# A change to a kernel

A Trainium2 kernel in raw Bass for eight cores. Each change is traced through the code before it is run; then its result is given, and at the end why.

## The inputs

From the reference program:

~~~python
kernel_name = 'mk_macaron_d1_jaxref_r8_aea259'
_drawn_inputs = setup_inputs
def setup_inputs(seed: int=0):
    np.random.seed(seed)
    _w = jnp.asarray
    def _L0_attn_setup():
        import jax, jax.numpy as jnp
        import numpy as np
        NUM_HEADS = 16
        key = jax.random.key(seed)
        ks = jax.random.split(key, 11)
        B, S, D = (4, 128, 128)
        M = 128
        hd = D // NUM_HEADS
        s = 0.02
        return {'x': jax.random.normal(ks[0], (B, S, D), jnp.float32), 'Wq': jax.random.normal(ks[1], (D, D), jnp.float32) * s, 'bq': jax.random.normal(ks[2], (D,), jnp.float32) * s, 'Wk': jax.random.normal(ks[3], (D, D), jnp.float32) * s, 'bk': jax.random.normal(ks[4], (D,), jnp.float32) * s, 'Wv': jax.random.normal(ks[5], (D, D), jnp.float32) * s, 'bv': jax.random.normal(ks[6], (D,), jnp.float32) * s, 'Wo': jax.random.normal(ks[7], (D, D), jnp.float32) * s, 'bo': jax.random.normal(ks[8], (D,), jnp.float32) * s, 'rel_k': jax.random.normal(ks[9], (2 * M + 1, hd), jnp.float32), 'rel_v': jax.random.normal(ks[10], (2 * M + 1, hd), jnp.float32)}
    _L0_attn_in = _L0_attn_setup()
    def _L0_ffn_setup():
        import jax, jax.numpy as jnp
        import numpy as np
        HIDDEN = 128
        INTER = 512
        key = jax.random.key(seed)
        k1, k2, k3, k4, k5 = jax.random.split(key, 5)
        hidden_states = jax.random.normal(k1, (4, 256, HIDDEN), dtype=jnp.float32)
        W1 = jax.random.normal(k2, (HIDDEN, INTER), dtype=jnp.float32) * (1.0 / np.sqrt(HIDDEN))
        b1 = jax.random.normal(k3, (INTER,), dtype=jnp.float32) * 0.02
        W2 = jax.random.normal(k4, (INTER, HIDDEN), dtype=jnp.float32) * (1.0 / np.sqrt(INTER))
        b2 = jax.random.normal(k5, (HIDDEN,), dtype=jnp.float32) * 0.02
        return {'hidden_states': hidden_states, 'W1': W1, 'b1': b1, 'W2': W2, 'b2': b2}
    _L0_ffn_in = _L0_ffn_setup()
    _d = {'L0_attn_x': _L0_attn_in['x'], 'L0_attn_Wq': _L0_attn_in['Wq'], 'L0_attn_bq': _L0_attn_in['bq'], 'L0_attn_Wk': _L0_attn_in['Wk'], 'L0_attn_bk': _L0_attn_in['bk'], 'L0_attn_Wv': _L0_attn_in['Wv'], 'L0_attn_bv': _L0_attn_in['bv'], 'L0_attn_Wo': _L0_attn_in['Wo'], 'L0_attn_bo': _L0_attn_in['bo'], 'L0_attn_rel_k': _L0_attn_in['rel_k'], 'L0_attn_rel_v': _L0_attn_in['rel_v'], 'L0_ffn_W1': _L0_ffn_in['W1'], 'L0_ffn_b1': _L0_ffn_in['b1'], 'L0_ffn_W2': _L0_ffn_in['W2'], 'L0_ffn_b2': _L0_ffn_in['b2']}
    _x0 = _d['L0_attn_x']
    _d['L0_attn_x'] = jax.random.normal(jax.random.fold_in(jax.random.key(seed), 1), (8, 512, 128), dtype=_x0.dtype)
    del _x0
    return _d
def setup_inputs(seed=0):
    import zlib
    import numpy as np
    out = dict(_drawn_inputs(seed))
    spreads = {}
    factors = {'L0_attn_Wq': 6.465,
     'L0_attn_bq': 8.0,
     'L0_attn_Wk': 8.0,
     'L0_attn_bk': 8.0,
     'L0_attn_Wv': 7.096,
     'L0_attn_bv': 8.0,
     'L0_attn_bo': 3.181,
     'L0_attn_rel_k': 5.117,
     'L0_ffn_b1': 5.104,
     'L0_ffn_b2': 3.433}
    for name, (base, spread) in spreads.items():
        noise = np.random.default_rng([zlib.crc32(name.encode()), seed]).standard_normal(out[name].shape)
        drawn = base * np.exp(spread * noise) if base else spread * noise
        out[name] = jnp.asarray(drawn.astype(out[name].dtype))
    for name, factor in factors.items():
        out[name] = (out[name] * factor).astype(out[name].dtype)
    return out
~~~

## The kernel

This version passes the check below. Parts that the changes do not touch are left out, as marked.

~~~python
from contextlib import ExitStack
import numpy as np
import concourse.bass as bass
from concourse import mybir
F32 = mybir.dt.float32
BF16 = mybir.dt.bfloat16
ALU = mybir.AluOpType
ACT = mybir.ActivationFunctionType
AX = mybir.AxisListType.X
CORES = 8
P = 128
S, D = 512, 128
H, HD = 16, 8
INTER = 512
REL = 128
NC = S // P
UQ = 32
UPG = P // UQ
UNITS = S // UQ
COLS = H * UQ
HALF_S = S // 2
EPS = 1e-5
SCALE = float(HD) ** -0.5
PAIRS = [(0, 0), (0, 1), (0, 2), (1, 0), (1, 1), (1, 2), (2, 0), (2, 1)]
PARTS = 3
NP = len(PAIRS)
Q_ROWS = [slice(0, 3), slice(3, 6), slice(6, 8)]
HALF = NP * HD
TR0, TRW = 512, 1024
NEARW = 2 * REL + 1
TV0 = 2 * P - 1
TVW = 3 * P
QUAD = 4
TILES = P // (QUAD * HD)
ROWQ = QUAD * TILES
SUM_ROW = 3 * HD
W_BUFS = 3
WARM_NORM, WARM_SPLIT, WARM_END = 3, 3, 2
def seat(h):
    return (h // 3, h % 3, 0) if h < 12 else (h - 12, 0, 1)
BY_QUADRANT = sorted(range(H), key=lambda h: (seat(h)[2], seat(h)[1], seat(h)[0]))
def small_constants():
    p = np.arange(P)
    ident = np.eye(P, dtype=np.float32)
# ... lines 45 to 67 left out
CW = small_constants().shape[1]
C_PART, C_OWN = P, P + PARTS
C_GATHER = C_OWN + 2 * QUAD
C_SEL = C_GATHER + 2 * (P + H)
SEL_K, SEL_R, SEL_N = 0, 6, 18
def build(nc, x, wqT, wkT, wvT, woT, bq, bk, bv, bo, relk_rows, relv_ext, w1, b1, w2, b2, cst, stk, out):
    with ExitStack() as ctx:
        def sb(name, shape, dt=F32):
            return ctx.enter_context(nc.sbuf_tensor(name, shape, dt))
        def ps(name, shape):
            return ctx.enter_context(nc.psum_tensor(name, shape, F32))
        def sem(name):
            return ctx.enter_context(nc.semaphore(name))
        stack_q = nc.dram_tensor("stack_q", (3, H, HD, NP, S), BF16).ap()
        w1_sb = sb("w1_sb", [P, INTER])
        w2_sb = sb("w2_sb", [P, NC, D])
        wq_sb, wk_sb, wv_sb, wo_sb = (sb(n, [P, D]) for n in ("wq_sb", "wk_sb", "wv_sb", "wo_sb"))
# ... lines 85 to 90 left out
        ident = cst_sb[:, 0:P]
# ... lines 92 to 100 left out
        x1 = sb("x1", [P, NC, D])
        xn3 = sb("xn3", [P, D])
        st4, mv4, rstd4 = sb("st4", [P, NC, 6]), sb("mv4", [P, NC, 2]), sb("rstd4", [P, NC])
# ... lines 104 to 116 left out
        mx = [sb(f"mx{i}", [P, COLS]) for i in range(2)]
        top = [sb(f"top{i}", [P, UPG]) for i in range(2)]
        mb = [sb(f"mb{i}", [P, COLS]) for i in range(2)]
        rown = sb("rown", [P, H, HALF])
        o_sb = sb("o_sb", [P, 2, P])
        rden, att, attT = sb("rden", [P, H]), sb("att", [P, P]), sb("attT", [P, P])
        xn4 = [w[0][:, 0, NC * i:NC * i + NC, :] for i in range(2)]
        xnT = [w[0][:, 1, 0:NC, :].rearrange("p m t -> p (m t)"), xn2T[:]]
        hT = w[0][:, 3].rearrange("p (i m) t -> p i (m t)", m=NC)
        def room(buf, sizes):
            flat, at = w[buf][:].rearrange("p c h q -> p (c h q)"), np.cumsum([0] + sizes)
            return [flat[:, int(a):int(z)] for a, z in zip(at, at[1:])]
        x_in, xb, relk_f, relk_rest, relk_mix, relk_part, kp, k_rest = room(
            1, [S, S, NEARW, NEARW, NEARW, NEARW, PARTS * S // 2, S])
        x_in, xb = (t.rearrange("p (c d) -> p c d", c=NC) for t in (x_in, xb))
# ... lines 132 to 135 left out
        ps_s = ps("ps_s", [P, NC * COLS])
        ps_x = ps("ps_x", [P, 4 * 512])
        ps_m = ps_x[:, 0:512]
        ps_r = ps_x[:, 512:1024]
        def ps_o(G):
            return ps_x[:, 1024:1536] if G < NC - 1 else ps_s[:, 3 * COLS:4 * COLS]
        def post(G, i, n=P):
            if G == NC - 1:
                bank = (ps_s[:, 2 * COLS:3 * COLS], ps_s[:, 0:COLS], ps_s[:, COLS:2 * COLS], ps_m)[i]
                return bank[:, 0:n]
            return ps_x[:, 1536 + P * i:1536 + P * i + n]
        x_loaded, cst_loaded, up_loaded, down_loaded = sem("x_loaded"), sem("cst_loaded"), sem("up_loaded"), sem("down_loaded")
        qkv_loaded, stk_loaded, relk_loaded = sem("qkv_loaded"), sem("stk_loaded"), sem("relk_loaded")
        late_loaded, tv_loaded = sem("late_loaded"), sem("tv_loaded")
        zeros_set, halves_set, zeroed, qeo_zeroed = sem("zeros_set"), sem("halves_set"), sem("zeroed"), sem("qeo_zeroed")
        ones_set, seats_set = sem("ones_set"), sem("seats_set")
        stats, var_made, rstds, xn_made = sem("stats"), sem("var_made"), sem("rstds"), sem("xn_made")
        transposed, xnT_made = sem("transposed"), sem("xnT_made")
        up_done, relu_done, down_done = sem("up_done"), sem("relu_done"), sem("down_done")
        half_made, xb_made, x1_made, x1_biased = sem("half_made"), sem("xb_made"), sem("x1_made"), sem("x1_biased")
        q_done, k_done, later_q_done, v_done = sem("q_done"), sem("k_done"), sem("later_q_done"), sem("v_done")
        k_part, q_part = [[sem(f"{n}_part{i}") for i in range(PARTS)] for n in "kq"]
        k_left, q_left, later_q, later_q_left = sem("k_left"), sem("q_left"), sem("later_q"), sem("later_q_left")
        q_low, even_odd = sem("q_low"), [sem("even_odd1"), sem("even_odd2")]
        tr_step = sem("tr_step")
# ... lines 161 to 180 left out
        x_t = x.rearrange("(t p) d -> p t d", p=P)
# ... lines 182 to 189 left out
        N_LATE = len(late_loads) + NC
        def at_least(e, s, n):
            if n > 0:
                e.wait_ge(s, n)
        def lay_values(n):
            src, dst = ps_o(0).rearrange("p (c h d) -> p c h d", c=NC, d=HD), (v_pad, v_far)[n]
            for place in range(4):
                lo, hi, step = (place, 12, 3) if place < 3 else (12, H, 1)
                c0 = HD * (place % 3)
                yield dst[:, :, lo:hi:step, c0:c0 + HD], src[:, :, lo:hi:step, :]
        LAST_HALVES = [slice(NC // 2, NC), slice(0, NC // 2)]
        CHUNK_HALVES = [((0, 1), (2, 3))] * (NC - 1) + [((2, 3), (0, 1))]
        LATER = [slice(P, 2 * P), slice(2 * P, S)]
        N_STORED = 16 * 3 * PARTS
# ... lines 204 to 211 left out
        K_SHARE = [4, 6]
        def cast_keys(copy, share, hf):
            pairs = (slice(0, K_SHARE[hf]), slice(K_SHARE[hf], H // 2))[share]
            bank = (ps_s, ps_x)[hf].rearrange("p (a s) -> p a s", s=HALF_S)
            return copy(k2[:, pairs, HALF_S * hf:HALF_S * (hf + 1)], bank[:, pairs])
        def load_queries(sp, g, pause=False):
            q = slice(P * g, P * g + P)
            for hp in range(2):
                rows = slice(HALF * hp, HALF * hp + HALF)
                if pause and hp:
                    sp.wait_ge(scored, NC * (UPG * (g - 1) + 1) + 2)
                sp.dma_start(qh[rows, g % 2].rearrange("r (a hp) q -> r hp a q", hp=2)[:, hp],
                             stack_q[0].rearrange("(a hp) d c s -> hp (d c) a s", hp=2)[hp][:, :, q]
                             ).then_inc(q_ready[g], 16)
                if pause:
                    sp.wait_ge(scored, NC * (UPG * (g - 1) + hp) + NC)
                sp.dma_start(qq[rows, g % 2], stack_q[1 + hp].rearrange("h d c s -> (d c) h s")[:, :, q]
                             ).then_inc(q_ready[g], 16)
        block = ctx.enter_context(nc.Block())
        @block.sync
        def _(sp):
            sp.dma_start(x_in, x_t).then_inc(x_loaded, 16)
            for loads, loaded in ((cst_loads, cst_loaded), (up_loads, up_loaded), (relk_loads, relk_loaded), (down_loads, down_loaded),
                                  ([(stk_f, stk)], stk_loaded), (qkv_loads, qkv_loaded), (tv_loads, tv_loaded), (late_loads, late_loaded)):
                for dst, src in loads:
                    sp.dma_start(dst, src).then_inc(loaded, 16)
            for c in range(NC):
                sp.dma_start(relv_far[:, c, :],
                             bass.AP(relv_ext.tensor, c // 2 * 2 * TV0 * HD, [[0, P], [1, HD]])).then_inc(late_loaded, 16)
            for n, cols in enumerate(LATER):
                for i, pairs in enumerate(Q_ROWS):
                    sp.wait_ge(even_odd[n], 2 * (i + 1))
                    for k, src in enumerate((qp, qe, qo)):
                        sp.dma_start(stack_q[k].rearrange("h d c s -> (h d) c s")[:, pairs, cols],
                                     src[:, i:i + 1, cols].to_broadcast([P, len(range(NP)[pairs]), cols.stop - cols.start])
                                     ).then_inc(q_stored, 16)
                if n == 0:
                    sp.wait_ge(q_stored, N_STORED)
                    load_queries(sp, 1)
            sp.wait_ge(q_stored, 2 * N_STORED)
            for g in range(2, NC):
                sp.wait_ge(scored, NC * UPG * (g - 1))
                load_queries(sp, g, pause=g == NC - 1)
            for G in range(NC):
                sp.wait_ge(fin_made, G + 1)
                sp.dma_start(out_t[G], out_sb[G][:]).then_inc(out_stored, 16)
            sp.wait_ge(out_stored, 16 * NC)
        @block.tensor
        def _(pe):
            def transpose_half(i, hf):
                for m in (2 * hf, 2 * hf + 1):
                    pe.wait_ge(xn_made, NC * i + m + 1)
                    bank = ps_s[:, HALF_S * hf:HALF_S * hf + HALF_S] if i else ps_x[:, 512 * hf:512 * hf + HALF_S]
                    mm = pe.transpose(bank[:, P * (m % 2):P * (m % 2) + P], xn4[i][:, m, :], ident)
                mm.then_inc(transposed, 1)
            def warm(n, bank):
                for _ in range(n):
                    pe.matmul(bank, zeros[:, 0:P], zeros[:], start=True, stop=True)
            def stack_queries(i):
                pe.wait_ge(q_part[i], 1)
                for beta in range(4):
                    for b in range(4):
                        mm = pe.matmul(ps_x[:, 512 * b + P * beta:512 * b + P * beta + P],
                                       stk_bf[32 * b:32 * b + 32, SEL_R + PARTS * beta + i, :], qp[32 * b:32 * b + 32, i, 0:P],
                                       start=(i == 0 and beta == 0), stop=(i == PARTS - 1 and beta == 3), skip_group_check=True)
                if i == PARTS - 1:
                    mm.then_inc(q_stacked, 1)
            def stack_keys(hf):
                for i in range(PARTS):
                    pe.wait_ge(k_part[i], hf + 1)
                    for al in range(2):
                        for b in range(4):
                            mm = pe.matmul((ps_s, ps_x)[hf][:, 512 * b + HALF_S * al:512 * b + HALF_S * (al + 1)],
                                           stk_bf[32 * b:32 * b + 32, SEL_K + PARTS * al + i, :],
                                           kp[32 * b:32 * b + 32, i, HALF_S * hf:HALF_S * (hf + 1)],
                                           start=(i == 0 and al == 0), stop=(i == PARTS - 1 and al == 1), skip_group_check=True)
                mm.then_inc(k_stacked, 1)
            def project_later_queries():
                pe.matmul(ps_r[:, 0:HALF_S], wq_sb[:], xnT[1][:, HALF_S:S], start=True, stop=True).then_inc(later_q_done, 1)
            def project_value_bias():
                pe.wait_ge(late_loaded, 16 * N_LATE)
                pe.matmul(ps_s[:, S:S + P], bv_sb[:].to_broadcast([P, P]), wo_sb[:],
                          start=True, stop=True).then_inc(bias_row_done, 1)
            def project_values():
                for c in range(NC):
                    mm = pe.matmul(ps_o(0)[:, P * c:P * c + P], xnT[1][:, P * c:P * c + P], wv_sb[:], start=True, stop=True)
                mm.then_inc(v_done, 1)
# ... lines 299 to 322 left out
            def turn(u):
                pe.wait_ge(maxed, u + 1)
                at_least(pe, max_copied, u)
                for b in range(UPG):
                    mm = pe.transpose(ps_m[:, P * b:P * b + P], mx[u % 2][:, P * b:P * b + P], ident)
                mm.then_inc(max_turned, 1)
            def spread_max(u):
                pe.wait_ge(top_made, u + 1)
                for b in range(UPG):
                    mm = pe.transpose(ps_m[:, P * b:P * b + P], top[u % 2][:, b:b + 1].to_broadcast([P, P]), ident)
                mm.then_inc(max_known, 1)
# ... lines 334 to 391 left out
            def turn_attention(G):
                pe.wait_ge(att_made, G + 1)
                pe.transpose(post(G, 2), att[:], ident).then_inc(att_turned, 1)
            def project(G):
                pe.wait_ge(attT_made, G + 1)
                pe.matmul(post(G, 0), attT[:], wo_sb[:], start=True, stop=True).then_inc(projected, 1)
            def transpose_x2(G):
                pe.wait_ge(xn3_made, G + 1)
                pe.transpose(post(G, 0), xn3[:], ident).then_inc(x2_transposed, 1)
            def up(G):
                pe.wait_ge(xn3T_made, G + 1)
                for i in range(NC):
                    mm = pe.matmul(post(G, i), w1_sb[:, P * i:P * i + P], xn3T[:], start=True, stop=True)
                    if i == NC - 1 or G == NC - 1:
                        mm.then_inc(x2_up_done, 1)
# ... lines 407 to 410 left out
                    if G == NC - 1:
                        pe.wait_ge((h3_made, h3_last)[i % 2], (G + 1, 1)[i % 2] + i // 2)
                    mm = pe.matmul(post(G, 0), h3T[G % 2][:, i, :], w2_sb[:, i, :], start=(i == 0), stop=(i == NC - 1))
                mm.then_inc(x2_down_done, 1)
            pe.wait_ge(zeros_set, 1)
            def first_up(hf, half):
                for i in (2 * half, 2 * half + 1):
                    mm = pe.matmul(ps_s[:, HALF_S * (NC * hf + i):HALF_S * (NC * hf + i + 1)], w1_sb[:, P * i:P * i + P],
                                   xnT[0][:, HALF_S * hf:HALF_S * (hf + 1)], start=True, stop=True)
                mm.then_inc(up_done, 1)
            def first_down(hf):
                pe.wait_ge(relu_done, hf + 1)
                for m in (2 * hf, 2 * hf + 1):
                    for i in range(NC):
                        mm = pe.matmul(ps_x[:, 512 * (2 + hf) + P * (m % 2):512 * (2 + hf) + P * (m % 2) + P],
                                       hT[:, i, P * m:P * m + P], w2_sb[:, i, :], start=(i == 0), stop=(i == NC - 1))
                mm.then_inc(down_done, 1)
            def project_keys(hf):
                pe.matmul(ps_s[:, S * (2 + hf):S * (2 + hf) + HALF_S], wk_sb[:],
                          xnT[1][:, HALF_S * hf:HALF_S * (hf + 1)], start=True, stop=True).then_inc(k_done, 1)
            pe.wait_ge(cst_loaded, 16)
            transpose_half(0, 0)
            pe.wait_ge(up_loaded, 16 * len(up_loads))
            pe.wait_ge(xnT_made, 1)
            first_up(0, 0)
            transpose_half(0, 1)
            first_up(0, 1)
            pe.wait_ge(xnT_made, 2)
            first_up(1, 0)
            pe.wait_ge(down_loaded, 16 * len(down_loads))
            first_down(0)
            first_up(1, 1)
            first_down(1)
            pe.wait_ge(qkv_loaded, 16 * len(qkv_loads))
            transpose_half(1, 0)
            pe.wait_ge(xnT_made, 3)
            pe.matmul(ps_s[:, S:S + HALF_S], wq_sb[:], xnT[1][:, 0:HALF_S], start=True, stop=True).then_inc(q_done, 1)
            project_keys(0)
            pe.wait_ge(stk_loaded, 16)
            pe.wait_ge(x1_made, 2)
            stack_queries(0)
            warm(WARM_NORM, ps_s[:, 3 * S:4 * S])
            stack_queries(1)
            transpose_half(1, 1)
            stack_queries(2)
            pe.wait_ge(xnT_made, 4)
            project_keys(1)
            pe.wait_ge(q_left, 1)
            project_value_bias()
            warm(WARM_SPLIT, ps_s[:, 0:S])
            pe.wait_ge(k_left, 2)
            pe.wait_ge(bias_row_made, 1)
            stack_keys(0)
            pe.wait_ge(q_cast_act, 2)
            pe.wait_ge(q_cast_dve, 2)
            stack_keys(1)
            pe.wait_ge(tr_step, TR_STEPS)
            pe.wait_ge(k_cast_act, 1)
            pe.wait_ge(k_cast_dve, 1)
# ... lines 470 to 589 left out
            down(2)
            down(3)
        @block.scalar
        def _(act):
            def copy_half(i, hf):
                act.wait_ge(transposed, 2 * i + hf + 1)
                bank = ps_s[:, HALF_S * hf:HALF_S * hf + HALF_S] if i else ps_x[:, 512 * hf:512 * hf + HALF_S]
                act.copy(xnT[i][:, HALF_S * hf:HALF_S * (hf + 1)], bank).then_inc(xnT_made, 1)
            def evacuate(t, pair):
                g, j = divmod(t, UPG)
                if j == 0 and pair == 0:
                    at_least(act, w_read, g - W_BUFS + 1)
                    if g == 2:
                        act.wait_ge(q_stored, 2 * N_STORED)
                act.wait_ge(scored, NC * t + 2 * pair + 2)
                dst = w[g % W_BUFS][:, 2 * pair:2 * pair + 2, :, UQ * j:UQ * j + UQ].rearrange("p c h q -> p (c h) q")
                src = ps_s[:, 2 * COLS * pair:2 * COLS * (pair + 1)].rearrange("p (a q) -> p a q", q=UQ)
                act.copy(dst, src).then_inc(evacuated, 1)
            def exponent(u, chunks=slice(0, NC)):
                g, j = divmod(u, UPG)
                second = int(chunks == LAST_HALVES[1])
# ... lines 611 to 613 left out
            def copy_max(u):
                act.wait_ge(max_known, u + 1)
                at_least(act, shifted, u - 1)
                act.copy(mb[u % 2][:], ps_m).then_inc(max_copied, 1)
            def copy_o(G):
                act.wait_ge(o_done, G + 1)
                at_least(act, compacted, G)
                act.copy(o_sb[:].rearrange("p r q -> p (r q)"), ps_o(G)[:, 0:2 * P]).then_inc(o_copied, 1)
            def copy_attention(G):
                act.wait_ge(att_turned, G + 1)
                at_least(act, projected, G)
                act.copy(attT[:], post(G, 2)).then_inc(attT_made, 1)
            def copy_x2(G):
                act.wait_ge(x2_transposed, G + 1)
                act.copy(xn3T[:], post(G, 0)).then_inc(xn3T_made, 1)
            def relu(G):
                act.wait_ge(x2_up_done, G + 1)
                for i in range(NC):
                    ins = act.activation(h3T[G % 2][:, i, :], post(G, i), ACT.Relu, bias=b1_sb[:, i:i + 1])
                ins.then_inc(h3_made, 1)
            def relu_last():
                for i in (0, 2):
                    act.wait_ge(x2_up_done, NC + i)
                    act.activation(h3T[(NC - 1) % 2][:, i, :], post(NC - 1, i), ACT.Relu,
                                   bias=b1_sb[:, i:i + 1]).then_inc(h3_made, 1)
            def first_relu(hf, half):
                act.wait_ge(up_done, 2 * hf + half + 1)
                for i in (2 * half, 2 * half + 1):
                    ins = act.activation(hT[:, i, HALF_S * hf:HALF_S * (hf + 1)],
                                         ps_s[:, HALF_S * (NC * hf + i):HALF_S * (NC * hf + i + 1)], ACT.Relu,
                                         bias=b1_sb[:, i:i + 1])
                if half == 1:
                    ins.then_inc(relu_done, 1)
            def table_edges(n):
                rows, a, z = slice(HALF * n, HALF * n + HALF), TR0 - REL + n, TR0 + REL + n
                act.copy(tr[rows, 0:a], tr[rows, a:a + 1].to_broadcast([HALF, a])).then_inc(tr_step, 1)
                act.copy(tr[rows, z + 1:TRW], tr[rows, z:z + 1].to_broadcast([HALF, TRW - z - 1])).then_inc(tr_step, 1)
            copy_half(0, 0)
            first_relu(0, 0)
            copy_half(0, 1)
            first_relu(0, 1)
            first_relu(1, 0)
            act.wait_ge(tr_step, 8)
            table_edges(0)
            first_relu(1, 1)
            table_edges(1)
            def upper_queries():
                act.wait_ge(q_done, 1)
                act.activation(qp[:, 0, 0:HALF_S], ps_s[:, S:S + HALF_S], ACT.Identity, bias=bq_sb[:, 0:1]).then_inc(q_part[0], 1)
            def middle_queries():
                act.wait_ge(q_left, 1)
                act.copy(qp[:, 1, 0:HALF_S], q_rest[:, 0:HALF_S]).then_inc(q_part[1], 1)
            def upper_keys(hf):
                act.wait_ge(k_done, hf + 1)
                act.activation(kp[:, 0, HALF_S * hf:HALF_S * (hf + 1)], ps_s[:, S * (2 + hf):S * (2 + hf) + HALF_S],
                               ACT.Identity, bias=bk_sb[:, 0:1]).then_inc(k_part[0], 1)
            def middle_keys(hf):
                cols = slice(HALF_S * hf, HALF_S * (hf + 1))
                act.wait_ge(k_left, hf + 1)
                act.copy(kp[:, 1, cols], k_rest[:, cols]).then_inc(k_part[1], 1)
            def query_cast(of_heads):
                act.wait_ge(q_stacked, 1)
                cast_queries(act.copy, 0, of_heads).then_inc(q_cast_act, 1)
            def key_cast(hf):
                act.wait_ge(k_stacked, hf + 1)
                cast_keys(act.copy, 0, hf).then_inc(k_cast_act, 1)
            def later_queries():
                act.wait_ge(later_q_done, 1)
                act.activation(q_rest[:, HALF_S:S], ps_r[:, 0:HALF_S], ACT.Identity, bias=bq_sb[:, 0:1]).then_inc(later_q, 1)
                act.wait_ge(later_q, 1)
                act.copy(qp[:, 0, HALF_S:S], q_rest[:, HALF_S:S]).then_inc(q_part[0], 1)
            def near_values():
                act.wait_ge(seats_set, 1)
                act.wait_ge(v_done, 1)
                for dst, src in lay_values(0):
                    act.copy(dst, src).then_inc(v_laid[0], 1)
            def later_middle():
                act.wait_ge(later_q_left, 1)
                act.copy(qp[:, 1, HALF_S:S], q_rest[:, HALF_S:S]).then_inc(q_part[1], 1)
            act.wait_ge(qkv_loaded, 16 * len(qkv_loads))
            copy_half(1, 0)
            upper_queries()
            upper_keys(0)
            middle_queries()
            copy_half(1, 1)
            middle_keys(0)
            act.wait_ge(zeroed, ZEROED)
            query_cast(True)
            upper_keys(1)
            act.wait_ge(bias_row_done, 1)
            act.copy(bias_row[:], ps_s[:, S:S + P]).then_inc(bias_row_made, 1)
            query_cast(False)
            middle_keys(1)
            key_cast(0)
            key_cast(1)
            evacuate(0, 0)
            evacuate(0, 1)
            evacuate(1, 0)
            later_queries()
# ... lines 713 to 788 left out
            copy_x2(2)
            relu(2)
            copy_x2(3)
            relu_last()
        @block.vector
        def _(dve):
            def moments(i, src, chunks):
                lo, hi = chunks[0], chunks[-1] + 1
                n0 = 2 * NC * i + 2 * lo
                for m in chunks:
                    dve.bn_stats(st4[:, m, :], src[:, m, :]).then_inc(stats, 1)
                for k, m in enumerate(chunks):
                    dve.wait_ge(stats, n0 + k + 1)
                    dve.bn_aggr(mv4[:, m, :], st4[:, m, :]).then_inc(stats, 1)
                dve.wait_ge(stats, n0 + 2 * len(chunks))
                dve.tensor_scalar(var4[:, lo:hi], mv4[:, lo:hi, 1], EPS, None, ALU.add).then_inc(var_made, 1)
            def normalise(i, src, chunks):
                dve.wait_ge(rstds, 2 * i + chunks[0] // 2 + 1)
                for m in chunks:
                    dve.tensor_scalar(xn4[i][:, m, :], src[:, m, :], mv4[:, m, 0:1], rstd4[:, m:m + 1],
                                      ALU.subtract, ALU.mult).then_inc(xn_made, 1)
            def first_residual(hf):
                dve.wait_ge(down_done, hf + 1)
                dve.wait_ge(xb_made, 1)
                dve.scalar_tensor_tensor(out=x1[:, 2 * hf:2 * hf + 2, :],
                                         in0=ps_x[:, 512 * (2 + hf):512 * (2 + hf) + HALF_S].rearrange("p (m d) -> p m d", m=2),
                                         scalar=0.5, in1=xb[:, 2 * hf:2 * hf + 2, :],
                                         op0=ALU.mult, op1=ALU.add).then_inc(x1_made, 1)
            def left_queries():
                dve.wait_ge(q_part[0], 1)
                dve.scalar_tensor_tensor(out=q_rest[:, 0:HALF_S], in0=ps_s[:, S:S + HALF_S], scalar=bq_sb[:, 0:1],
                                         in1=qp[:, 0, 0:HALF_S], op0=ALU.add, op1=ALU.subtract).then_inc(q_left, 1)
            def left_keys(hf):
                cols = slice(HALF_S * hf, HALF_S * (hf + 1))
                dve.wait_ge(k_part[0], hf + 1)
                dve.scalar_tensor_tensor(out=k_rest[:, cols], in0=ps_s[:, S * (2 + hf):S * (2 + hf) + HALF_S],
                                         scalar=bk_sb[:, 0:1], in1=kp[:, 0, cols],
                                         op0=ALU.add, op1=ALU.subtract).then_inc(k_left, 1)
            def lower_queries():
                dve.wait_ge(q_part[1], 1)
                dve.tensor_tensor(qp[:, 2, 0:P], q_rest[:, 0:P], qp[:, 1, 0:P], ALU.subtract).then_inc(q_part[2], 1)
            def lower_keys():
                dve.wait_ge(k_part[1], 1)
                dve.tensor_tensor(kp[:, 2, 0:HALF_S], k_rest[:, 0:HALF_S], kp[:, 1, 0:HALF_S], ALU.subtract).then_inc(k_part[2], 1)
            def query_cast(of_heads):
                dve.wait_ge(q_stacked, 1)
                cast_queries(dve.tensor_copy, 1, of_heads).then_inc(q_cast_dve, 1)
            def key_cast(hf):
                dve.wait_ge(k_stacked, hf + 1)
                cast_keys(dve.tensor_copy, 1, hf).then_inc(k_cast_dve, 1)
# ... lines 839 to 867 left out
            def unit_max(t):
                dve.wait_ge(mtmp_made, t + 2)
                at_least(dve, max_turned, t - 1)
                dve.tensor_tensor(mx[t % 2][:], mtmp[:, 0].rearrange("p h q -> p (h q)"),
                                  mtmp[:, 1].rearrange("p h q -> p (h q)"), ALU.max).then_inc(maxed, 1)
            def top_of(u):
                dve.wait_ge(max_turned, u + 1)
                at_least(dve, max_known, u - 1)
                dve.reduce_max(top[u % 2][:], ps_m.rearrange("p (b k) -> p b k", b=UPG), axis=AX).then_inc(top_made, 1)
# ... lines 877 to 883 left out
            def invert_sums(G):
                dve.wait_ge(compacted, G + 1)
                at_least(dve, att_made, G)
                dve.reciprocal(rden[:], post(G, 0, P + H)[:, P:P + H]).then_inc(rden_made, 1)
# ... lines 888 to 893 left out
            def second_residual(G):
                dve.wait_ge(projected, G + 1)
                dve.wait_ge(x1_biased, 1)
                dve.tensor_tensor(x2[G][:], post(G, 0), x1[:, G, :], ALU.add).then_inc(x2_made, 1)
            def second_moments(G):
# ... lines 899 to 902 left out
                dve.wait_ge(x2_stats, 2 * G + 2)
                dve.tensor_scalar(var[:], mv[:, 1:2], EPS, None, ALU.add).then_inc(x2_var, 1)
            def second_norm(G):
                dve.wait_ge(x2_rstd, G + 1)
                at_least(dve, x2_transposed, G)
                dve.tensor_scalar(xn3[:], x2[G][:], mv[:, 0:1], rstd[:, 0:1],
                                  ALU.subtract, ALU.mult).then_inc(xn3_made, 1)
            def finish(G):
                dve.wait_ge(x2_down_done, G + 1)
                dve.wait_ge(x2_biased, G + 1)
                dve.scalar_tensor_tensor(out=out_sb[G][:], in0=post(G, 0), scalar=0.5, in1=x2[G][:],
                                         op0=ALU.mult, op1=ALU.add).then_inc(fin_made, 1)
            dve.memset(zeros[:], 0.0).then_inc(zeros_set, 1)
            dve.memset(qh[:, 0].rearrange("p h q -> p (h q)").bitcast(F32), 0.0).then_inc(zeroed, 1)
            dve.memset(qq[:, 0].rearrange("p h q -> p (h q)").bitcast(F32), 0.0).then_inc(zeroed, 1)
            dve.wait_ge(x_loaded, 16)
            halves = [range(0, 2), range(2, 4)]
            for half in halves:
                moments(0, x_in, half)
            for half in halves:
                normalise(0, x_in, half)
            dve.wait_ge(cst_loaded, 16)
            dve.wait_ge(relk_loaded, 16)
            dve.tensor_copy(relk_part, relk_f).then_inc(tr_step, 1)
            dve.wait_ge(tr_step, 1)
            dve.tensor_tensor(relk_rest, relk_f, relk_part, ALU.subtract).then_inc(tr_step, 1)
            dve.tensor_scalar(relk_mix, relk_part, part[:, 0:1], None, ALU.mult).then_inc(tr_step, 1)
            dve.wait_ge(tr_step, 3)
            dve.tensor_copy(relk_part, relk_rest).then_inc(tr_step, 1)
            dve.wait_ge(tr_step, 4)
            dve.tensor_tensor(relk_rest, relk_rest, relk_part, ALU.subtract).then_inc(tr_step, 1)
            dve.scalar_tensor_tensor(out=relk_mix, in0=relk_part, scalar=part[:, 1:2], in1=relk_mix,
                                     op0=ALU.mult, op1=ALU.add).then_inc(tr_step, 1)
            dve.wait_ge(tr_step, 6)
            for n in range(2):
                rows, j0 = slice(HALF * n, HALF * n + HALF), TR0 - REL + n
                dve.scalar_tensor_tensor(out=tr[rows, j0:j0 + NEARW], in0=relk_rest[rows], scalar=part[rows, 2:3],
                                         in1=relk_mix[rows], op0=ALU.mult, op1=ALU.add).then_inc(tr_step, 1)
            first_residual(0)
            dve.wait_ge(x1_made, 1)
            moments(1, x1, halves[0])
            normalise(1, x1, halves[0])
            first_residual(1)
            dve.wait_ge(x1_made, 2)
            moments(1, x1, halves[1])
            dve.wait_ge(qkv_loaded, 16 * len(qkv_loads))
            left_queries()
            normalise(1, x1, halves[1])
            lower_queries()
            left_keys(0)
            query_cast(True)
            lower_keys()
            left_keys(1)
            query_cast(False)
            key_cast(0)
            key_cast(1)
            def bias_x1():
                dve.wait_ge(bias_summed, 1)
                dve.tensor_tensor(x1[:], x1[:], bo_sb[:].unsqueeze(1).to_broadcast([P, NC, D]), ALU.add).then_inc(x1_biased, 1)
            def relu_rest():
                for i in (1, 3):
                    dve.wait_ge(x2_up_done, NC + i)
                    dve.tensor_scalar(h3T[(NC - 1) % 2][:, i, :], post(NC - 1, i), b1_sb[:, i:i + 1], 0.0, ALU.add,
                                      ALU.max).then_inc(h3_last, 1)
# ... lines 967 to 1063 left out
        def _(pool):
            def root(norm, lo, hi):
                pool.wait_ge(var_made, norm)
                pool.tensor_tensor(rstd4[:, lo:hi], var4[:, lo:hi], minus_half[:, lo:hi], ALU.pow).then_inc(rstds, 1)
            def later_block(n):
                cols = LATER[n]
                for i in range(PARTS):
                    pool.wait_ge(q_part[i] if i < 2 else q_low, n + 1)
                    for k, dst in enumerate((qe, qo)):
                        pool.tensor_copy(dst[:, i, cols].rearrange("p (s two) -> p s two", two=2)[:, :, k],
                                         qp[:, i, cols].rearrange("p (s two) -> p s two", two=2)[:, :, k]
                                         ).then_inc(even_odd[n], 1)
                    if i == 1:
                        pool.tensor_tensor(qp[:, 2, cols], q_rest[:, cols], qp[:, 1, cols], ALU.subtract).then_inc(q_low, 1)
            pool.memset(minus_half[:], -0.5).then_inc(halves_set, 1)
            pool.memset(v_pad[:], 0.0).then_inc(ones_set, 1)
            pool.memset(v_far[:], 0.0).then_inc(ones_set, 1)
            pool.wait_ge(halves_set, 1)
            for hf in range(2):
                root(1 + hf, 2 * hf, 2 * hf + 2)
            pool.wait_ge(xn_made, NC)
            pool.memset(qh[:, 1].rearrange("p h q -> p (h q)").bitcast(F32), 0.0).then_inc(zeroed, 1)
            pool.wait_ge(down_loaded, 16 * len(down_loads))
            pool.tensor_scalar(b2_half[:], b2_sb[:], 0.5, None, ALU.mult).then_inc(half_made, 1)
            pool.wait_ge(half_made, 1)
            pool.wait_ge(x_loaded, 16)
            pool.tensor_tensor(xb, x_in, b2_half[:].unsqueeze(1).to_broadcast([P, NC, D]),
                               ALU.add).then_inc(xb_made, 1)
            pool.wait_ge(ones_set, 2)
            for dst in (v_pad, v_far):
                for place in range(4):
                    lo, hi, step = (place, 12, 3) if place < 3 else (12, H, 1)
                    c1 = SUM_ROW + place % 3
                    ins = pool.memset(dst[:, :, lo:hi:step, c1:c1 + 1], 1.0)
            ins.then_inc(seats_set, 1)
            for dst in (qe, qo):
                pool.memset(dst.rearrange("p i s -> p (i s)").bitcast(F32), 0.0).then_inc(qeo_zeroed, 1)
# ... lines 1101 to 1110 left out
            def later_left():
                pool.wait_ge(later_q, 1)
                pool.wait_ge(q_part[0], 2)
                pool.tensor_tensor(q_rest[:, HALF_S:S], q_rest[:, HALF_S:S], qp[:, 0, HALF_S:S],
                                   ALU.subtract).then_inc(later_q_left, 1)
            def root_x2(G):
                pool.wait_ge(x2_var, G + 1)
                pool.tensor_tensor(rstd[:], var[:], minus_half[:, 0:1], ALU.pow).then_inc(x2_rstd, 1)
            def bias_x2(G):
                pool.wait_ge(xn3_made, G + 1)
                pool.tensor_tensor(x2[G][:], x2[G][:], b2_half[:], ALU.add).then_inc(x2_biased, 1)
# ... lines 1122 to 1131 left out
TR_STEPS = 12
ZEROED = 3
def kernel(**inputs):
# ... lines 1135 to 1137 left out
    def rows(v):
        return np.broadcast_to(v, (P, v.shape[0]))
# ... lines 1140 to 1150 left out
    args = [nc.dram_tensor(k, v.shape, mybir.dt.from_np(v.dtype), kind="ExternalInput").ap()
            for k, v in maps[0].items()]
    out = nc.dram_tensor("out", (S, D), F32, kind="ExternalOutput").ap()
# ... lines 1154 to 1157 left out
~~~

## The check

Each version is built for the chip and then run in the instruction-level simulator with its race detector on. The run must end, and the outputs must be finite and agree with the reference within bounds. A version can fail by a data race, a semaphore race, a deadlock, NaN or inf, wrong values, a read of memory that it has not written, or a refusal by the build. The simulator fills memory that was never written with NaN and refuses most reads of bytes that still belong to an earlier tile. The race detector takes semaphore waits and drains, with what follows from them, as order. Queue order serves between TensorE's matmuls and transposes, except in the row-tile case below; on another engine it does not order a compute instruction's write after an earlier compute instruction's read, whatever the distance. It also counts as data races, when nothing orders them, two engines on one PSUM bank and 32-partition quadrant, reads included; two matmuls from different row tiles of one tiling mode into one bank and quadrant; and two Pool instructions in which different Q7 cores both read or both write the same 16 partitions, the cores being counted from each operand's start partition. A wait on an engine's compute instruction covers its earlier compute instructions. Most reads of SBUF or PSUM bytes last written under another tensor's name are refused, padding included.

## Change 1, to the kernel above

~~~diff
--- before.py
+++ after.py
@@ -35,7 +35,7 @@
 ROWQ = QUAD * TILES
 SUM_ROW = 3 * HD
 W_BUFS = 3
-WARM_NORM, WARM_SPLIT, WARM_END = 3, 3, 2
+WARM_NORM, WARM_SPLIT, WARM_END = (2, 3, 1), 4, 2
 def seat(h):
     return (h // 3, h % 3, 0) if h < 12 else (h - 12, 0, 1)
 BY_QUADRANT = sorted(range(H), key=lambda h: (seat(h)[2], seat(h)[1], seat(h)[0]))
@@ -120,7 +120,7 @@
         rown = sb("rown", [P, H, HALF])
         o_sb = sb("o_sb", [P, 2, P])
         rden, att, attT = sb("rden", [P, H]), sb("att", [P, P]), sb("attT", [P, P])
-        xn4 = [w[0][:, 0, NC * i:NC * i + NC, :] for i in range(2)]
+        xc4 = [w[0][:, 0, NC * i:NC * i + NC, :] for i in range(2)]
         xnT = [w[0][:, 1, 0:NC, :].rearrange("p m t -> p (m t)"), xn2T[:]]
         hT = w[0][:, 3].rearrange("p (i m) t -> p i (m t)", m=NC)
         def room(buf, sizes):
@@ -139,18 +139,24 @@
         ps_r = ps_x[:, 512:1024]
         def ps_o(G):
             return ps_x[:, 1024:1536] if G < NC - 1 else ps_s[:, 3 * COLS:4 * COLS]
+        def norm_banks(i, hf):
+            if i == 0:
+                return ps_x[:, 512 * hf:512 * hf + HALF_S], ps_x[:, 512 * hf + HALF_S:512 * (hf + 1)]
+            return ps_s[:, HALF_S * hf:HALF_S * (hf + 1)], ps_s[:, S * (hf + 1) + HALF_S:S * (hf + 2)]
         def post(G, i, n=P):
             if G == NC - 1:
                 bank = (ps_s[:, 2 * COLS:3 * COLS], ps_s[:, 0:COLS], ps_s[:, COLS:2 * COLS], ps_m)[i]
                 return bank[:, 0:n]
             return ps_x[:, 1536 + P * i:1536 + P * i + n]
-        x_loaded, cst_loaded, up_loaded, down_loaded = sem("x_loaded"), sem("cst_loaded"), sem("up_loaded"), sem("down_loaded")
+        x_loaded = [sem("x_loaded0"), sem("x_loaded1")]
+        cst_loaded, up_loaded, down_loaded = sem("cst_loaded"), sem("up_loaded"), sem("down_loaded")
         qkv_loaded, stk_loaded, relk_loaded = sem("qkv_loaded"), sem("stk_loaded"), sem("relk_loaded")
         late_loaded, tv_loaded = sem("late_loaded"), sem("tv_loaded")
         zeros_set, halves_set, zeroed, qeo_zeroed = sem("zeros_set"), sem("halves_set"), sem("zeroed"), sem("qeo_zeroed")
         ones_set, seats_set = sem("ones_set"), sem("seats_set")
-        stats, var_made, rstds, xn_made = sem("stats"), sem("var_made"), sem("rstds"), sem("xn_made")
-        transposed, xnT_made = sem("transposed"), sem("xnT_made")
+        stats, var_made, rstds, xc_made = sem("stats"), sem("var_made"), sem("rstds"), sem("xc_made")
+        transposed, xcT_made = sem("transposed"), sem("xcT_made")
+        rstd_known, xnT_made = sem("rstd_known"), sem("xnT_made")
         up_done, relu_done, down_done = sem("up_done"), sem("relu_done"), sem("down_done")
         half_made, xb_made, x1_made, x1_biased = sem("half_made"), sem("xb_made"), sem("x1_made"), sem("x1_biased")
         q_done, k_done, later_q_done, v_done = sem("q_done"), sem("k_done"), sem("later_q_done"), sem("v_done")
@@ -230,7 +236,8 @@
         block = ctx.enter_context(nc.Block())
         @block.sync
         def _(sp):
-            sp.dma_start(x_in, x_t).then_inc(x_loaded, 16)
+            for hf in range(2):
+                sp.dma_start(x_in[:, 2 * hf:2 * hf + 2], x_t[:, 2 * hf:2 * hf + 2]).then_inc(x_loaded[hf], 16)
             for loads, loaded in ((cst_loads, cst_loaded), (up_loads, up_loaded), (relk_loads, relk_loaded), (down_loads, down_loaded),
                                   ([(stk_f, stk)], stk_loaded), (qkv_loads, qkv_loaded), (tv_loads, tv_loaded), (late_loads, late_loaded)):
                 for dst, src in loads:
@@ -260,10 +267,15 @@
         def _(pe):
             def transpose_half(i, hf):
                 for m in (2 * hf, 2 * hf + 1):
-                    pe.wait_ge(xn_made, NC * i + m + 1)
-                    bank = ps_s[:, HALF_S * hf:HALF_S * hf + HALF_S] if i else ps_x[:, 512 * hf:512 * hf + HALF_S]
-                    mm = pe.transpose(bank[:, P * (m % 2):P * (m % 2) + P], xn4[i][:, m, :], ident)
+                    pe.wait_ge(xc_made, NC * i + m + 1)
+                    mm = pe.transpose(norm_banks(i, hf)[0][:, P * (m % 2):P * (m % 2) + P], xc4[i][:, m, :], ident)
                 mm.then_inc(transposed, 1)
+            def spread_root(i, hf):
+                pe.wait_ge(rstds, 2 * i + hf + 1)
+                for m in (2 * hf, 2 * hf + 1):
+                    mm = pe.transpose(norm_banks(i, hf)[1][:, P * (m % 2):P * (m % 2) + P],
+                                      rstd4[:, m:m + 1].to_broadcast([P, P]), ident)
+                mm.then_inc(rstd_known, 1)
             def warm(n, bank):
                 for _ in range(n):
                     pe.matmul(bank, zeros[:, 0:P], zeros[:], start=True, stop=True)
@@ -414,6 +426,7 @@
                 mm.then_inc(x2_down_done, 1)
             pe.wait_ge(zeros_set, 1)
             def first_up(hf, half):
+                pe.wait_ge(xnT_made, hf + 1)
                 for i in (2 * half, 2 * half + 1):
                     mm = pe.matmul(ps_s[:, HALF_S * (NC * hf + i):HALF_S * (NC * hf + i + 1)], w1_sb[:, P * i:P * i + P],
                                    xnT[0][:, HALF_S * hf:HALF_S * (hf + 1)], start=True, stop=True)
@@ -425,40 +438,46 @@
                         mm = pe.matmul(ps_x[:, 512 * (2 + hf) + P * (m % 2):512 * (2 + hf) + P * (m % 2) + P],
                                        hT[:, i, P * m:P * m + P], w2_sb[:, i, :], start=(i == 0), stop=(i == NC - 1))
                 mm.then_inc(down_done, 1)
+            def project_first_queries():
+                pe.wait_ge(xnT_made, 3)
+                pe.matmul(ps_s[:, S:S + HALF_S], wq_sb[:], xnT[1][:, 0:HALF_S], start=True, stop=True).then_inc(q_done, 1)
             def project_keys(hf):
+                pe.wait_ge(xnT_made, 2 + hf + 1)
                 pe.matmul(ps_s[:, S * (2 + hf):S * (2 + hf) + HALF_S], wk_sb[:],
                           xnT[1][:, HALF_S * hf:HALF_S * (hf + 1)], start=True, stop=True).then_inc(k_done, 1)
             pe.wait_ge(cst_loaded, 16)
             transpose_half(0, 0)
+            spread_root(0, 0)
             pe.wait_ge(up_loaded, 16 * len(up_loads))
-            pe.wait_ge(xnT_made, 1)
             first_up(0, 0)
             transpose_half(0, 1)
+            spread_root(0, 1)
             first_up(0, 1)
-            pe.wait_ge(xnT_made, 2)
             first_up(1, 0)
+            first_up(1, 1)
             pe.wait_ge(down_loaded, 16 * len(down_loads))
             first_down(0)
-            first_up(1, 1)
             first_down(1)
             pe.wait_ge(qkv_loaded, 16 * len(qkv_loads))
+            warm(WARM_NORM[0], ps_x[:, 0:S])
             transpose_half(1, 0)
-            pe.wait_ge(xnT_made, 3)
-            pe.matmul(ps_s[:, S:S + HALF_S], wq_sb[:], xnT[1][:, 0:HALF_S], start=True, stop=True).then_inc(q_done, 1)
+            spread_root(1, 0)
+            warm(WARM_NORM[1], ps_x[:, 0:S])
+            project_first_queries()
             project_keys(0)
+            transpose_half(1, 1)
+            spread_root(1, 1)
             pe.wait_ge(stk_loaded, 16)
             pe.wait_ge(x1_made, 2)
             stack_queries(0)
-            warm(WARM_NORM, ps_s[:, 3 * S:4 * S])
+            warm(WARM_NORM[2], ps_s[:, 3 * S:4 * S])
             stack_queries(1)
-            transpose_half(1, 1)
+            project_keys(1)
             stack_queries(2)
-            pe.wait_ge(xnT_made, 4)
-            project_keys(1)
             pe.wait_ge(q_left, 1)
+            pe.wait_ge(k_left, 2)
             project_value_bias()
             warm(WARM_SPLIT, ps_s[:, 0:S])
-            pe.wait_ge(k_left, 2)
             pe.wait_ge(bias_row_made, 1)
             stack_keys(0)
             pe.wait_ge(q_cast_act, 2)
@@ -593,8 +612,7 @@
         def _(act):
             def copy_half(i, hf):
                 act.wait_ge(transposed, 2 * i + hf + 1)
-                bank = ps_s[:, HALF_S * hf:HALF_S * hf + HALF_S] if i else ps_x[:, 512 * hf:512 * hf + HALF_S]
-                act.copy(xnT[i][:, HALF_S * hf:HALF_S * (hf + 1)], bank).then_inc(xnT_made, 1)
+                act.copy(xnT[i][:, HALF_S * hf:HALF_S * (hf + 1)], norm_banks(i, hf)[0]).then_inc(xcT_made, 1)
             def evacuate(t, pair):
                 g, j = divmod(t, UPG)
                 if j == 0 and pair == 0:
@@ -636,27 +654,20 @@
                     act.wait_ge(x2_up_done, NC + i)
                     act.activation(h3T[(NC - 1) % 2][:, i, :], post(NC - 1, i), ACT.Relu,
                                    bias=b1_sb[:, i:i + 1]).then_inc(h3_made, 1)
-            def first_relu(hf, half):
-                act.wait_ge(up_done, 2 * hf + half + 1)
-                for i in (2 * half, 2 * half + 1):
+            for hf in range(2):
+                copy_half(0, hf)
+            for hf in range(2):
+                for i in range(NC):
+                    act.wait_ge(up_done, 2 * hf + i // 2 + 1)
                     ins = act.activation(hT[:, i, HALF_S * hf:HALF_S * (hf + 1)],
                                          ps_s[:, HALF_S * (NC * hf + i):HALF_S * (NC * hf + i + 1)], ACT.Relu,
                                          bias=b1_sb[:, i:i + 1])
-                if half == 1:
-                    ins.then_inc(relu_done, 1)
-            def table_edges(n):
+                ins.then_inc(relu_done, 1)
+            act.wait_ge(tr_step, 8)
+            for n in range(2):
                 rows, a, z = slice(HALF * n, HALF * n + HALF), TR0 - REL + n, TR0 + REL + n
                 act.copy(tr[rows, 0:a], tr[rows, a:a + 1].to_broadcast([HALF, a])).then_inc(tr_step, 1)
                 act.copy(tr[rows, z + 1:TRW], tr[rows, z:z + 1].to_broadcast([HALF, TRW - z - 1])).then_inc(tr_step, 1)
-            copy_half(0, 0)
-            first_relu(0, 0)
-            copy_half(0, 1)
-            first_relu(0, 1)
-            first_relu(1, 0)
-            act.wait_ge(tr_step, 8)
-            table_edges(0)
-            first_relu(1, 1)
-            table_edges(1)
             def upper_queries():
                 act.wait_ge(q_done, 1)
                 act.activation(qp[:, 0, 0:HALF_S], ps_s[:, S:S + HALF_S], ACT.Identity, bias=bq_sb[:, 0:1]).then_inc(q_part[0], 1)
@@ -694,16 +705,16 @@
             copy_half(1, 0)
             upper_queries()
             upper_keys(0)
+            copy_half(1, 1)
             middle_queries()
-            copy_half(1, 1)
             middle_keys(0)
+            upper_keys(1)
             act.wait_ge(zeroed, ZEROED)
             query_cast(True)
-            upper_keys(1)
             act.wait_ge(bias_row_done, 1)
             act.copy(bias_row[:], ps_s[:, S:S + P]).then_inc(bias_row_made, 1)
+            middle_keys(1)
             query_cast(False)
-            middle_keys(1)
             key_cast(0)
             key_cast(1)
             evacuate(0, 0)
@@ -792,21 +803,25 @@
             relu_last()
         @block.vector
         def _(dve):
-            def moments(i, src, chunks):
+            def token_stats(i, src, chunks):
+                for m in chunks:
+                    dve.bn_stats(st4[:, m, :], src[:, m, :]).then_inc(stats, 1)
+            def moments(i, chunks):
                 lo, hi = chunks[0], chunks[-1] + 1
                 n0 = 2 * NC * i + 2 * lo
-                for m in chunks:
-                    dve.bn_stats(st4[:, m, :], src[:, m, :]).then_inc(stats, 1)
                 for k, m in enumerate(chunks):
                     dve.wait_ge(stats, n0 + k + 1)
                     dve.bn_aggr(mv4[:, m, :], st4[:, m, :]).then_inc(stats, 1)
                 dve.wait_ge(stats, n0 + 2 * len(chunks))
                 dve.tensor_scalar(var4[:, lo:hi], mv4[:, lo:hi, 1], EPS, None, ALU.add).then_inc(var_made, 1)
-            def normalise(i, src, chunks):
-                dve.wait_ge(rstds, 2 * i + chunks[0] // 2 + 1)
+            def centre(i, src, chunks):
                 for m in chunks:
-                    dve.tensor_scalar(xn4[i][:, m, :], src[:, m, :], mv4[:, m, 0:1], rstd4[:, m:m + 1],
-                                      ALU.subtract, ALU.mult).then_inc(xn_made, 1)
+                    dve.tensor_scalar(xc4[i][:, m, :], src[:, m, :], mv4[:, m, 0:1], None, ALU.subtract).then_inc(xc_made, 1)
+            def normalise(i, hf):
+                dve.wait_ge(xcT_made, 2 * i + hf + 1)
+                dve.wait_ge(rstd_known, 2 * i + hf + 1)
+                cols = xnT[i][:, HALF_S * hf:HALF_S * (hf + 1)]
+                dve.tensor_tensor(cols, cols, norm_banks(i, hf)[1], ALU.mult).then_inc(xnT_made, 1)
             def first_residual(hf):
                 dve.wait_ge(down_done, hf + 1)
                 dve.wait_ge(xb_made, 1)
@@ -915,12 +930,14 @@
             dve.memset(zeros[:], 0.0).then_inc(zeros_set, 1)
             dve.memset(qh[:, 0].rearrange("p h q -> p (h q)").bitcast(F32), 0.0).then_inc(zeroed, 1)
             dve.memset(qq[:, 0].rearrange("p h q -> p (h q)").bitcast(F32), 0.0).then_inc(zeroed, 1)
-            dve.wait_ge(x_loaded, 16)
             halves = [range(0, 2), range(2, 4)]
-            for half in halves:
-                moments(0, x_in, half)
-            for half in halves:
-                normalise(0, x_in, half)
+            for hf in range(2):
+                dve.wait_ge(x_loaded[hf], 16)
+                token_stats(0, x_in, halves[hf])
+                moments(0, halves[hf])
+                centre(0, x_in, halves[hf])
+            for hf in range(2):
+                normalise(0, hf)
             dve.wait_ge(cst_loaded, 16)
             dve.wait_ge(relk_loaded, 16)
             dve.tensor_copy(relk_part, relk_f).then_inc(tr_step, 1)
@@ -940,19 +957,23 @@
                                          in1=relk_mix[rows], op0=ALU.mult, op1=ALU.add).then_inc(tr_step, 1)
             first_residual(0)
             dve.wait_ge(x1_made, 1)
-            moments(1, x1, halves[0])
-            normalise(1, x1, halves[0])
+            token_stats(1, x1, halves[0])
+            moments(1, halves[0])
+            centre(1, x1, halves[0])
             first_residual(1)
             dve.wait_ge(x1_made, 2)
-            moments(1, x1, halves[1])
+            token_stats(1, x1, halves[1])
+            normalise(1, 0)
+            moments(1, halves[1])
+            centre(1, x1, halves[1])
             dve.wait_ge(qkv_loaded, 16 * len(qkv_loads))
             left_queries()
-            normalise(1, x1, halves[1])
+            normalise(1, 1)
+            left_keys(0)
             lower_queries()
-            left_keys(0)
-            query_cast(True)
             lower_keys()
             left_keys(1)
+            query_cast(True)
             query_cast(False)
             key_cast(0)
             key_cast(1)
@@ -1081,12 +1102,12 @@
             pool.wait_ge(halves_set, 1)
             for hf in range(2):
                 root(1 + hf, 2 * hf, 2 * hf + 2)
-            pool.wait_ge(xn_made, NC)
             pool.memset(qh[:, 1].rearrange("p h q -> p (h q)").bitcast(F32), 0.0).then_inc(zeroed, 1)
             pool.wait_ge(down_loaded, 16 * len(down_loads))
             pool.tensor_scalar(b2_half[:], b2_sb[:], 0.5, None, ALU.mult).then_inc(half_made, 1)
             pool.wait_ge(half_made, 1)
-            pool.wait_ge(x_loaded, 16)
+            for loaded in x_loaded:
+                pool.wait_ge(loaded, 16)
             pool.tensor_tensor(xb, x_in, b2_half[:].unsqueeze(1).to_broadcast([P, NC, D]),
                                ALU.add).then_inc(xb_made, 1)
             pool.wait_ge(ones_set, 2)
~~~

### Trace

1. The diff, hunk by hunk:
- `WARM_NORM` becomes a tuple (2, 3, 1) and `WARM_SPLIT` becomes 4.
- `xn4` becomes `xc4`, over the same bytes of `w[0]`.
- New `norm_banks(i, hf)` returns one PSUM area for the transposed data and one for the spread root.
- `x_loaded` becomes two semaphores; `xn_made` becomes `xc_made`; `xcT_made` and `rstd_known` are new.
- SP loads x in two halves.
- PE: `transpose_half` uses `norm_banks(...)[0]`; new `spread_root` transposes a broadcast of `rstd4` into `norm_banks(...)[1]`.
- PE: `first_up` and the projections carry their own `xnT_made` waits. The order of `first_up(1, 1)`, `first_down(0)`, `transpose_half(1, 1)`, `project_keys(1)` and the warm matmuls changes.
- ACT: `copy_half` now increments `xcT_made`. Both copies come first, then all relus, then the table edges. Later calls are reordered.
- DVE: `moments` is split into `token_stats` and `moments`; `centre` subtracts the mean; `normalise` multiplies `xnT` in place by the spread root. The order of the splits changes.
- Pool: `xn_made` wait dropped before the `qh[:, 1]` memset; two x waits.

2. Loads. SP increments `x_loaded[0]` and `x_loaded[1]` by 16 each, one DMA per semaphore. DVE waits `x_loaded[hf]` before `token_stats(0, x_in, halves[hf])`, which reads only chunks 2hf and 2hf+1. Pool waits for both before it reads all of `x_in`. Separate semaphores keep one DMA's partial counts out of the other wait, so this closes.

3. Statistics counts. For i=0, hf=0: two `bn_stats` make `stats` 2, n0=0, waits 1 and 2, two `bn_aggr` make 4, wait 4. For hf=1: n0=4, 6 after the stats, waits 5 and 6, then 8. For i=1, hf=0: n0=8, ending at 12. For i=1, hf=1: 14 after the stats, and `normalise(1, 0)` stands between without touching `stats`; waits 13 and 14, then 16. The counts agree.

4. Does `centre` overwrite or read anything unordered? It reads `mv4` after the full `stats` wait and writes `xc4[i]`. PE waits `xc_made` ≥ NC*i+m+1: 1 and 2 for the first half, 7 and 8 for the last. The second `bn_aggr` into `mv4` comes after `down_done`, which PE reaches only after having waited on `xc_made`, so the earlier reads are covered.

5. `rstd4` reuse. `root(3, ...)` is not among the printed lines, though `rstds` must reach 4 as before. Pool's third write follows `var_made` 3, hence `down_done` 1, hence PE's `spread_root(0, *)`. That closes.

6. Can the new waits form a cycle? PE `spread_root(0, 0)` needs `rstds` 1, from Pool, from `var_made` 1. DVE `normalise(0, 0)` needs `xcT_made` 1 (ACT, after `transposed` 1) and `rstd_known` 1. `first_up(0, 0)` needs `xnT_made` 1. ACT copies both halves before any relu; the second copy needs `transposed` 2, which PE issues after `first_up(0, 0)`, itself not waiting for a relu. Then `first_up(1, 0)` and `first_up(1, 1)` write `ps_s` banks 2 and 3, whereas the first relus read banks 0 and 1. For i=1, `project_first_queries` needs `xnT_made` 3, given by `normalise(1, 0)` after `first_residual(1)`, whose `down_done` 2 was issued earlier. `stack_queries(1)` needs `q_part[1]`, after ACT `copy_half(1, 1)`, whose `transposed` 4 stands earlier in PE's queue. No cycle shows.

7. Operands of `spread_root`: `rstd4[:, m:m + 1].to_broadcast([P, P])` with `ident` has the same form as `spread_max`. The transposed broadcast for chunk m carries each token's root along the free dimension on every partition, which matches `xnT` with tokens in columns. The values are right.

8. PSUM for i=0. `norm_banks(0, 0)` gives `ps_x[:, 0:256]` and `ps_x[:, 256:512]`. A bank is 2 KiB, 512 fp32, and `ps_s` and `ps_x` together fill all eight banks, so both areas lie in one bank of `ps_x`, all four quadrants. Are ACT's read of one and PE's write of the other ordered?
 PE: `transpose_half(0, 0)` ends in `mm.then_inc(transposed, 1)`; next `spread_root(0, 0)` does `pe.wait_ge(rstds, 2 * i + hf + 1)`, value 1, and writes columns 256 to 511.
 ACT: `act.wait_ge(transposed, 2 * i + hf + 1)`, value 1, then reads columns 0 to 255 and increments `xcT_made`.
 PE has no wait on `xcT_made`. `rstds` 1 comes from Pool after `var_made` 1, which DVE gives before even centring; ACT's copy is not in that chain. In the other direction, ACT waits on the transposes, not on the spread. Neither order exists. The Trainium skill's PSUM page says that disjoint columns of one bank and quadrant still collide between engines, reads included. The check counts it too.

9. The same for i=0, hf=1: `ps_x[:, 512:768]` is read by `copy_half(0, 1)` and `ps_x[:, 768:1024]` is written by `spread_root(0, 1)`, which waits only for `rstds` 2. The pair is unordered again.

10. i=1: data goes to `ps_s` bank 0; the roots go to columns 768:1024 (bank 1) and 1280:1536 (bank 2). `spread_root(1, 0)` against `copy_half(1, 0)`: different banks. `transpose_half(1, 1)` writes bank 0 after PE has waited `xnT_made` 3, which implies `xcT_made` 3, so that pair is closed. `project_first_queries` writes bank 1 after DVE has read the root there, closed as well. But `project_keys(0)` writes columns 1024:1280 of bank 2, and ACT `upper_keys(0)` reads them after `k_done` 1, while `spread_root(1, 1)` writes columns 1280:1536 of that bank behind `rstds` 4 alone. `rstds` 4 descends from DVE's moments and not from `upper_keys(0)`. A third unordered bank pair.

11. Remaining places. `warm(WARM_NORM[0], ps_x[:, 0:S])` follows `xnT_made` 1, so DVE's bank read is over. DVE `left_keys(0)` follows `normalise(1, 1)`, hence `rstd_known` 4. Pool's dropped wait stood before the memset of `qh[:, 1]`, a buffer that has no new neighbour. The lines left out from `cast_queries` decide nothing here.

12. Forecast. No build refusal, cycle or unwritten read appears, and the arithmetic is sound. The first fault met is step 8: PE's root spread and ACT's copy share a `ps_x` bank in the very first half with no semaphore between them, whatever the timing. Steps 9 and 10 repeat it. A data race of the PSUM bank kind is expected.

Verdict before the run: it fails with a data race (chance of passing: 3 in 100).

### Result

The version failed with a data race.

~~~text
PsumBankConflict: PSUM bank conflict (core 0): PE WRITE(ps_x) and the earlier Activation READ(ps_x) both use PSUM bank 4, partitions 0-31, and nothing orders them: the earlier instruction is Activation instruction #1 and engine PE is only synchronized with Activation instructions through #0.
Prior Instruction I-2549 : ACT TensorCopy wait:S[transposed]>=1 out=[dt.float32@weights0_set+2048:[[8192, 128], [1, 256]]] in=[dt.float32@ps_x_set:[[2048, 128], [1, 256]]]  update:S[xcT_made]++1
Current Instruction I-136 :  PE Matmult wait:S[rstds]>=1 out=[dt.float32@ps_x_set+256:[[2048, 128], [1, 128]]] in=[dt.float32@cst_sb_set:[[619, 128], [1, 128]], dt.float32@rstd4_set:[[4, 128], [0, 128]]] start_tensor_calc=True stop_tensor_calc=True is_transpose=True tile_size=(128, 128) tile_position=(0, 0) 
~~~

## Trying a fix

Step 8 holds: PE I-136, the `spread_root(0, 0)` write at `ps_x` column 256, and ACT I-2549, the `copy_half(0, 0)` read, share bank 4. A wait on `xcT_made` in `spread_root` orders them, cures step 9, and covers step 10, where `upper_keys(0)` precedes `copy_half(1, 1)`.

~~~diff
--- before.py
+++ after.py
@@ -273,4 +273,5 @@
             def spread_root(i, hf):
                 pe.wait_ge(rstds, 2 * i + hf + 1)
+                pe.wait_ge(xcT_made, 2 * i + hf + 1)
                 for m in (2 * hf, 2 * hf + 1):
                     mm = pe.transpose(norm_banks(i, hf)[1][:, P * (m % 2):P * (m % 2) + P],
~~~

The counts 1 to 4 match ACT's four copies in order. Each copy needs only transposes, or `q_done` and `k_done` 1, that PE issues before the matching spread, so no cycle arises. Count 4 also follows the ACT read of bank 2 in `upper_keys(0)`. The remaining risk is a second fault in left-out lines, such as the query casts or Pool's dropped wait. A pass is likely. Chance of passing: 88 in 100.

The patched version passed the check.

The run confirms that the wait on `xcT_made` leaves no reported fault; it was not run on a chip and does not test steps 9 and 10 alone. The patch cures the fault but gives up the overlap of copy and spread, and `spread_root(1, 0)` did not need it: its banks differ. "Each copy needs only transposes" is false: `copy_half(1, 0)` also follows `up_done` 4, `tr_step` 8 and `qkv_loaded`, none of which needs `spread_root(1, 0)`, so the finding of no cycle stands. `norm_banks` could be mended instead.

## Why change 1 failed

The deciding rule is in the check and in the Trainium skill's PSUM page: two engines on one bank and quadrant collide even at disjoint columns, reads included. On a chip the two accesses could overlap; the page reports an error status and mostly wrong data for colliding reads (not run for this kernel). Before the change, nothing wrote the other half of that bank while ACT's copy could be running.

The trace in hindsight. The forecast was right, and step 8, which holds, decided it. Step 9 follows from the printed lines, step 10 from them and the left-out calls for `rstds` 4, but no run tested either alone. In the patched version the one wait orders those pairs too.

Step 5 rests partly on left-out lines: the printed loop `for hf in range(2): root(1 + hf, ...)` covers `rstds` 1 and 2, and the calls for 3 and 4 are not printed. The failing result left steps 6 and 7 unsettled; the patched version, which has one wait more, supports them in the simulator only.

To carry over. When a change puts a second product into the free half of a PSUM bank, check that every two accesses to that bank by different engines in one 32-partition quadrant are ordered, reads included; disjoint columns do not separate them, while another bank or another quadrant does.
